# A change to a kernel

A Trainium2 kernel in raw Bass. Each change is traced through the code before it is run; then its result is given, and at the end why.

## The inputs

From the reference program:

~~~python
kernel_name = 'mk_macaron_d1_jaxref_r8_3621d6'
_drawn_inputs = setup_inputs
def setup_inputs(seed: int=0):
    np.random.seed(seed)
    _w = jnp.asarray
    def _L0_attn_setup():
        import jax, jax.numpy as jnp
        import numpy as np
        B, N, DE, H, DH = (2, 128, 128, 16, 64)
        DK = H * DH
        MIN_EXP = -30.0
        EPS = 0.0001
        key = jax.random.key(seed)
        ks = jax.random.split(key, 8)
        def g(i, shape, sc=1.0):
            return jax.random.normal(ks[i], shape, jnp.float32) * sc
        freqs = 10000.0 ** (-np.arange(DH // 2, dtype=np.float64) / (DH // 2))
        omega = jnp.asarray(np.tile(freqs[None, :], (H, 1)), jnp.float32)
        return {'x': g(0, (B, N, DE)), 'Wq': g(1, (DE, 2 * DK), 1.0 / np.sqrt(DE)), 'Wk': g(2, (DE, 2 * DK), 1.0 / np.sqrt(DE)), 'Wv': g(3, (DE, 2 * DK), 1.0 / np.sqrt(DE)), 'Wo': g(4, (2 * DK, DE), 1.0 / np.sqrt(2 * DK)), 'omega': omega, 'mu_raw': g(5, (H,)) - 2.0, 'sigma_raw': g(6, (H,)), 'eta_raw': jnp.ones((H,), jnp.float32), 'gamma_raw': jnp.ones((H,), jnp.float32), 'tau': jnp.ones((H,), jnp.float32), 'nu_raw': jnp.ones((H,), jnp.float32) * 4.0}
    _L0_attn_in = _L0_attn_setup()
    def _L0_ffn_setup():
        import jax, jax.numpy as jnp
        import numpy as np
        B, S, D = (4, 256, 128)
        E, K = (8, 2)
        H = 176
        key = jax.random.key(seed)
        kx, kr, k1, k2, k3 = jax.random.split(key, 5)
        s = 0.02
        return {'x': jax.random.normal(kx, (B, S, D), dtype=jnp.float32), 'w_router': jax.random.normal(kr, (E, D), dtype=jnp.float32) * s, 'w1': jax.random.normal(k1, (E, D, H), dtype=jnp.float32) * s, 'w2': jax.random.normal(k2, (E, H, D), dtype=jnp.float32) * s, 'w3': jax.random.normal(k3, (E, D, H), dtype=jnp.float32) * s}
    _L0_ffn_in = _L0_ffn_setup()
    _d = {'L0_attn_x': _L0_attn_in['x'], 'L0_attn_Wq': _L0_attn_in['Wq'], 'L0_attn_Wk': _L0_attn_in['Wk'], 'L0_attn_Wv': _L0_attn_in['Wv'], 'L0_attn_Wo': _L0_attn_in['Wo'], 'L0_attn_omega': _L0_attn_in['omega'], 'L0_attn_mu_raw': _L0_attn_in['mu_raw'], 'L0_attn_sigma_raw': _L0_attn_in['sigma_raw'], 'L0_attn_eta_raw': _L0_attn_in['eta_raw'], 'L0_attn_gamma_raw': _L0_attn_in['gamma_raw'], 'L0_attn_tau': _L0_attn_in['tau'], 'L0_attn_nu_raw': _L0_attn_in['nu_raw'], 'L0_ffn_w_router': _L0_ffn_in['w_router'], 'L0_ffn_w1': _L0_ffn_in['w1'], 'L0_ffn_w2': _L0_ffn_in['w2'], 'L0_ffn_w3': _L0_ffn_in['w3']}
    _x0 = _d['L0_attn_x']
    _d['L0_attn_x'] = jax.random.normal(jax.random.fold_in(jax.random.key(seed), 1), (8, 512, 128), dtype=_x0.dtype)
    del _x0
    return _d
def setup_inputs(seed=0):
    import zlib
    import numpy as np
    out = dict(_drawn_inputs(seed))
    spreads = {'L0_attn_eta_raw': (1.0, 0.6),
     'L0_attn_gamma_raw': (1.0, 0.6),
     'L0_attn_tau': (1.0, 0.2),
     'L0_attn_nu_raw': (4.0, 0.6)}
    factors = {'L0_ffn_w_router': 8.0, 'L0_ffn_w1': 8.0, 'L0_ffn_w2': 8.0, 'L0_ffn_w3': 8.0}
    for name, (base, spread) in spreads.items():
        noise = np.random.default_rng([zlib.crc32(name.encode()), seed]).standard_normal(out[name].shape)
        drawn = base * np.exp(spread * noise) if base else spread * noise
        out[name] = jnp.asarray(drawn.astype(out[name].dtype))
    for name, factor in factors.items():
        out[name] = (out[name] * factor).astype(out[name].dtype)
    return out
~~~

## The kernel

This version passes the check below. Parts that the changes do not touch are left out, as marked.

~~~python
from contextlib import ExitStack
import numpy as np
import concourse.bass as bass
from concourse import mybir
F32 = mybir.dt.float32
F32R = mybir.dt.float32r
ALU = mybir.AluOpType
ACT = mybir.ActivationFunctionType
AX = mybir.AxisListType
P = 128
D = 128
B, N = 8, 512
TILES = N // P
TT = B * TILES
H, DH = 16, 64
NE, FH = 8, 176
HC = NE * FH // P
# ... lines 18 to 37 left out
def mm3(pe, out, lhs, rhs, start, stop):
    pe.matmul(out, lhs[1], rhs[0], start=start, stop=False)
    pe.matmul(out, lhs[0], rhs[1], start=False, stop=False)
    return pe.matmul(out, lhs[0], rhs[0], start=False, stop=stop)
# ... lines 42 to 59 left out
def dense_phase(nc, s, layer):
    first, last_phase = layer == 0, layer == 1
    tag = f"_d{layer}"
    with ExitStack() as ctx:
        sb = lambda name, shape, dt=F32: ctx.enter_context(nc.sbuf_tensor(name + tag, shape, dt))
        sem = lambda name: s.D1[name] if last_phase and name in s.D1 else ctx.enter_context(nc.semaphore(name + tag))
# ... lines 66 to 83 left out
        guw_done, silu_done, gated_done, hid_done, hi_done, lo_done = (sem(n) for n in (
# ... lines 85 to 87 left out
        var_done, ln_done, root_done, rstd_done, dve = (sem(n) for n in (
            "var_done", "ln_done", "root_done", "rstd_done", "dve"))
        xn_dve, xn_act, xt_done, xhi_done, xlo_done = (sem(n) for n in (
# ... lines 91 to 93 left out
        if first:
# ... lines 95 to 115 left out
            ang_done, turns_done, wrap_done, abs_done, cos_done, sin_done, trig_out = (sem(n) for n in (
# ... lines 117 to 125 left out
        SLOTS = B * HC
# ... lines 127 to 161 left out
        def _(sp):
            if first:
                x_d = s.x.rearrange("b (i p) d -> p (b i) d", p=P)
                def load_x(q):
                    sp.dma_start(s.x_sb[:, q * 8:(q + 1) * 8, :], x_d[:, q * 8:(q + 1) * 8, :]).then_inc(x_in[q], 16)
# ... lines 167 to 188 left out
                sp.wait_ge(cos_done, 4)
# ... lines 190 to 196 left out
                for q, table in enumerate((1, 2, 2, 1)):
                    rows = slice(q * DH // 2, (q + 1) * DH // 2)
                    sp.dma_start(s.cos0[rows, :], s.trig_d[0, 0]).then_inc(s.S["trig_in0"], 16)
                    sp.dma_start(s.sin0[rows, :], s.trig_d[table, 0]).then_inc(s.S["trig_in0"], 16)
# ... lines 201 to 207 stand in the diff
                    sp.dma_start(s.out.rearrange("b (i p) d -> p b i d", p=P)[:, c],
                                 s.x_sb[:, c * TILES:(c + 1) * TILES, :]).then_inc(stored, 16)
                sp.wait_ge(stored, 16 * B)
# ... lines 211 to 217 stand in the diff
                    pe.wait_ge(xlo_done, j)
                for q in range(TILES):
                    last = pe.transpose(bank[:, q * P:(q + 1) * P], xn[:, j % 2, q], s.ident[:])
                last.then_inc(xt_done, 1)
            def route(b):
                g = group_of(b)
                both = scratch(g)[0]
                pe.wait_ge(xlo_done, b + 1)
                if g > 0:
                    pe.wait_ge(hid_done, LOGIT_AT[GROUPS[g][0]] // HC * HC)
                for q in range(TILES):
                    toks = slice((b * TILES + q) * P, (b * TILES + q + 1) * P)
                    out = both[:, (b - GROUPS[g][0]) * TILES + q]
                    pe.matmul(out.rearrange("p a e -> p (a e)"), s.xT[0][:, toks], s.wr[:],
                              start=True, stop=False)
                    last = pe.matmul(out[:, 0], s.xT[1][:, toks], s.wr[:, 0:NE], start=False, stop=True)
                last.then_inc(logit_done, 1)
            def spread(b):
# ... lines 236 to 240 left out
                if b in REFINED and (first or b < 3):
                    pe.wait_ge(rstd_done, REFINED[b])
# ... lines 243 to 246 left out
            def products(e):
                c, k, par = e // HC, e % HC, e % 2
                hid_cols = slice(k * P, (k + 1) * P)
                up_cols = slice((HC + k) * P, (HC + k + 1) * P)
                toks = slice(c * N, (c + 1) * N)
                xT = (s.xT[0][:, toks], s.xT[1][:, toks])
                if k == 0:
                    pe.wait_ge(xlo_done, c + 1)
                if first and c == 0:
                    pe.wait_ge(w13_lo, 1 + sum(k >= lo for lo, hi in PIECES[1:]))
                wait(pe, silu_done, e - 1)
                mm3(pe, g_bank[par], tuple(w[:, hid_cols] for w in s.w13), xT, True, True)
                wait(pe, gated_done, e - 1)
                mm3(pe, u_bank[par], tuple(w[:, up_cols] for w in s.w13), xT, True, True).then_inc(guw_done, 1)
            def down(e):
                c, k, par = e // HC, e % HC, e % 2
                if first and c == 0:
                    pe.wait_ge(w2_lo, 1 + sum(k >= lo for lo, hi in PIECES2[1:]))
                pe.wait_ge(lo_done, e + 1)
                if k == 0:
                    wait(pe, x_done, c - 1)
                    pe.wait_ge(xlo_done, turned_before(e))
                mm3(pe, y_bank[c % 2], tuple(w[:, k * P:(k + 1) * P] for w in s.w2s),
                    (hid_hi[:, par], hid_lo[:, par]), k == 0, k == HC - 1).then_inc(y_slot, 1)
            def turn_y(c):
                pe.wait_ge(y_out, c + 1)
# ... lines 273 to 278 stand in the diff
                for k in range(4):
                    last = pe.transpose(value_bank(g)[:, k * P:(k + 1) * P], wv_raw[:, g * 4 + k], s.ident[:])
                last.then_inc(wv_t, 1)
# ... lines 282 to 287 left out
            if first:
# ... lines 289 to 297 left out
            for e in range(SLOTS):
# ... lines 299 to 315 left out
                if e in VALUE_AT:
                    value_turn(VALUE_AT.index(e))
                if e - 2 in VALUE_AT:
# ... lines 319 to 339 stand in the diff
                par = e % 2
                a.wait_ge(guw_done, e + 1)
                wait(a, gated_done, e - 1)
                a.activation(silu[:, par], g_bank[par], ACT.Silu).then_inc(silu_done, 1)
            def copy_out(c):
                a.wait_ge(y_slot, (c + 1) * HC)
                wait(a, y_turned, c)
                a.activation(yT[:], y_bank[c % 2], ACT.Copy, scale=0.5).then_inc(y_out, 1)
            def root(n, b0, b1):
                nc.scalar.preload_act_table_set("natural_log_exp_and_others")
                a.wait_ge(var_done, n + 1)
                a.activation(root_y[:, tiles(b0, b1)], var[:, tiles(b0, b1)], ACT.Ln).then_inc(ln_done, 1)
                a.wait_ge(ln_done, n + 1)
                a.activation(root_y[:, tiles(b0, b1)], root_y[:, tiles(b0, b1)], ACT.Exp,
                             scale=-0.5).then_inc(root_done, 1)
            def normalise(j, q0, q1):
                b = j % B
                if q0 == 0:
                    wait(a, xt_done, j - 1)
                for q in range(q0, q1):
                    t = b * TILES + q
                    last = a.activation(xn[:, j % 2, q], s.x_sb[:, t, :], ACT.Identity,
                                        bias=shift[:, t:t + 1], scale=rstd[:, t:t + 1])
                if q1 == TILES:
                    last.then_inc(xn_act, 1)
            def high(j, bank):
                b = j % B
                a.wait_ge(xt_done, j + 1)
                a.activation(s.xT[0][:, b * N:(b + 1) * N], bank, ACT.Copy).then_inc(xhi_done, 1)
# ... lines 369 to 384 left out
            def angles(g):
                a.wait_ge(angle_in, 32)
                a.activation(angle[:, g], t_row[:], ACT.Identity, scale=omega[:, g:g + 1]).then_inc(ang_done, 1)
# ... lines 388 to 390 left out
            def sine(g, out, scale):
                a.wait_ge(wrap_done, 6 * (g + 1))
                a.activation(out[:, g], angle[:, g], ACT.Sin, scale=scale).then_inc(sin_done, 1)
            def cosine(g):
                a.wait_ge(abs_done, g + 1)
                a.activation(cos_t[:, g], cos_t[:, g], ACT.Sin, bias=half_pi[:], scale=-1.0).then_inc(cos_done, 1)
            if first:
                nc.scalar.preload_act_table_set("natural_log_exp_and_others")
                a.wait_ge(sm_e, 1)
                a.activation(sc[:, 0, 0:H], head_in[:, 0], ACT.Exp, scale=-1.0).then_inc(sm_ln, 1)
                a.activation(sc[:, 2], sc[:, 1], ACT.Exp, scale=-1.0).then_inc(sm_ln, 1)
# ... lines 402 to 408 left out
                a.wait_ge(rstd_done, 1)
# ... lines 410 to 422 left out
            for e in range(SLOTS):
# ... lines 424 to 440 left out
                if first and e == 2:
                    root(1, 2, 5)
                if e in EXP_AT:
                    if first or e == EXP_AT[1]:
                        root(EXP_AT.index(e) + 1, *((5, B), (0, 3))[EXP_AT.index(e) - 1])
                    exponentials(EXP_AT.index(e))
                if first and e == 72:
                    root(4, 3, 6)
                for j0, table in ((0, TURN_AT), (B, AGAIN_AT)):
                    b = at(table, e + 2)
                    if b is not None:
                        a.wait_ge(rstd_done, (2 if b < 5 else 3) if j0 == 0 else 4 + b // 3)
# ... lines 453 to 456 left out
                if first and e == 83:
                    a.wait_ge(s.S["w_in"], 16)
                    a.activation(s.wqk0[0], s.wqk_raw, ACT.Copy).then_inc(s.S["w_hi"], 1)
                for g in range(4 if first else 0):
# ... lines 461 to 476 left out
                    a.wait_ge(wp_mm, g + 1)
                    a.activation(s.wp[0][:, g * N:(g + 1) * N], value_bank(g), ACT.Copy).then_inc(wp_hi, 1)
            if first:
# ... lines 480 to 489 stand in the diff
                cols = slice(PIECES[n][0] * P, PIECES[n][1] * P)
                halves = tuple(w[:].rearrange("p (a c) -> p a c", a=2)[:, :, cols] for w in s.w13)
                g.wait_ge(w13_hi, n + 1)
                g.tensor_tensor(halves[1], w13_raw[:, :, cols], halves[0].bitcast(F32),
                                ALU.subtract).then_inc(w13_lo, 1)
            def down_low(n):
                cols = slice(PIECES2[n][0] * P, PIECES2[n][1] * P)
                g.wait_ge(w2_hi, n + 1)
                g.tensor_tensor(s.w2s[1][:, cols], w2_raw[:, cols], s.w2s[0][:, cols].bitcast(F32),
                                ALU.subtract).then_inc(w2_lo, 1)
            if first:
# ... lines 501 to 505 left out
            for e in range(SLOTS):
# ... lines 507 to 509 left out
                g.tensor_tensor(hid_lo[:, par], hid[:, par], hid_hi[:, par].bitcast(F32),
                                ALU.subtract).then_inc(lo_done, 1)
        @block.vector
        def _(v):
# ... lines 514 to 519 left out
            def moments(b):
                v.wait_ge(x_in[b // 2], 16)
                for t in range(b * TILES, (b + 1) * TILES):
                    last = v.bn_stats(stats[:, t, :], s.x_sb[:, t, :])
                last.then_inc(stats_raw, 1)
            def aggregate(b0, b1):
                v.wait_ge(stats_raw, b1)
                for t in range(b0 * TILES, b1 * TILES):
                    last = v.bn_aggr(s.mv[:, t, :], stats[:, t, :])
                step(last)
            def variance(b0, b1):
                ts(var[:, tiles(b0, b1)], s.mv[:, tiles(b0, b1), 1], LN_EPS, None, ALU.add).then_inc(var_done, 1)
            def refine(n, b0, b1, bank):
# ... lines 533 to 535 left out
                v.wait_ge(root_done, n + 1)
# ... lines 537 to 542 left out
                tt(shift[:, at_], mean, rstd[:, at_], ALU.mult).then_inc(rstd_done, 1)
            def normalise(j, q0, q1):
# ... lines 545 to 549 left out
                last.then_inc(xn_dve, 1)
            def low(j, bank):
                b = j % B
                cols = slice(b * N, (b + 1) * N)
                v.wait_ge(xhi_done, j + 1)
                tt(s.xT[1][:, cols], bank, s.xT[0][:, cols].bitcast(F32), ALU.subtract).then_inc(xlo_done, 1)
# ... lines 556 to 559 left out
            def route_gap(g):
# ... lines 561 to 566 left out
                tt(gap[:, 0:n], logits, wide(sm[:, 0, 0:n], n), ALU.subtract).then_inc(gap_done, 1)
# ... lines 568 to 599 left out
            def gate(e):
                par = e % 2
                v.wait_ge(silu_done, e + 1)
                tt(gated[:, par], u_bank[par], silu[:, par], ALU.mult).then_inc(gated_done, 1)
            def weigh(e):
                c, k, par = e // HC, e % HC, e % 2
                if k == 0:
                    v.wait_ge(wb_done, c + 1)
                v.wait_ge(gated_done, e + 1)
                wait(v, lo_done, e - 1)
                tt(hid[:, par], w_bank[c % 2], gated[:, par], ALU.mult).then_inc(hid_done, 1)
# ... lines 611 to 691 left out
            if first:
# ... lines 693 to 701 left out
                tt(s.wr[:, NE:2 * NE], wr_raw[:], s.wr[:, 0:NE].bitcast(F32), ALU.subtract).then_inc(wr_lo, 1)
                refine(0, 0, 2, w_bank[0])
                v.wait_ge(rstd_done, 1)
# ... lines 705 to 722 left out
            for e in range(SLOTS):
# ... lines 724 to 794 left out
                for g in range(4):
                    if e == (28, 40, 61, 72)[g]:
                        cols = slice(g * N, (g + 1) * N)
                        v.wait_ge(wp_hi, g + 1)
                        tt(s.wp[1][:, cols], value_bank(g), s.wp[0][:, cols].bitcast(F32), ALU.subtract).then_inc(wp_lo, 1)
# ... lines 800 to 819 left out
                if e == 85:
                    v.wait_ge(s.S["w_hi"], 1)
                    tt(s.wqk0[1], s.wqk_raw, s.wqk0[0].bitcast(F32), ALU.subtract).then_inc(s.S["w_lo"], 1)
            if first:
# ... lines 824 to 826 left out
                v.wait_ge(s.S["qk_done"], 1)
                tt(two(s.by_sin), two(s.pQK[:]), both(s.sin0), ALU.mult).then_inc(s.S["bs_done"], 1)
                tt(two(s.by_cos), two(s.pQK[:]), both(s.cos0), ALU.mult).then_inc(s.S["cos_done"], 1)
            add_out(B - 1)
def attention_phase(nc, s):
    PAIRS = H * B
    with ExitStack() as ctx:
        sb = lambda name, shape, dt=F32: ctx.enter_context(nc.sbuf_tensor(name, shape, dt))
        sem = lambda name: ctx.enter_context(nc.semaphore(name))
# ... lines 836 to 842 left out
        squares, rot, knorm, u, z = s.squares, s.rot, s.knorm, s.u, s.z
# ... lines 844 to 852 left out
        S = s.S
        trig_in = (S["trig_in0"], S["trig_in1"])
        block = ctx.enter_context(nc.Block())
        both = lambda t: t[:].unsqueeze(1).broadcast_to([P, 2, N])
# ... lines 857 to 867 left out
        def live(i, r):
            return not isinstance(i, int) or 0 <= i * 16 + r < PAIRS
# ... lines 870 to 874 left out
        D = s.D1
# ... lines 876 to 888 left out
        def _(sp):
            def load(i, off):
                h, par = i * 2 + off, off % 2
                wait(sp, S["w_lo"], h)
                apart(sp, S["sp_passed"])
                wait(sp, S["cos_done"], (h - 1) * B)
# ... lines 895 to 900 left out
            def a_step(i, r):
                c = r + 2
                if live(i, c):
# ... lines 904 to 907 left out
                    sp.dma_start(crossed[0:DH, :], by_sin[DH:P, :]).then_inc(S["crossed_in"], 16)
                    sp.dma_start(crossed[DH:P, :], by_sin[0:DH, :]).then_inc(S["crossed_in"], 16)
# ... lines 910 to 913 left out
        def _(pe):
# ... lines 915 to 922 left out
            def norms(i, r):
                n = i * 16 + r
                wait(pe, S["sq_done"], n + 1)
                wait(pe, S["norm_done"], n)
                wait(pe, S["qn_done"], n)
                if n == PAIRS - 1:
                    pe.wait_ge(D["rstd_done"], 1)
                if live(i, r - 2) and parity(r - 2) == 0:
                    wait(pe, S["val_done"], values_made(i, r - 2))
                pe.matmul(s.p6[:], s.ones[:], squares[:, N:2 * N], start=True, stop=True).then_inc(S["kn_done"], 1)
# ... lines 933 to 935 left out
                last.then_inc(S["q2_done"], 1)
            def project(i, r):
                n, par, b = i * 16 + r, parity(r), r % B
                if b == 0:
                    wait(pe, S["w_hi"], i * 2 + r // B + 1)
                    wait(pe, S["w_lo"], i * 2 + r // B + 1)
                wait(pe, S["sq_done"], n)
                if n in (6, 7):
                    pe.wait_ge(S["late_lo"], n - 5)
                toks = slice(b * N, (b + 1) * N)
                for j in range(2):
                    last = mm3(pe, s.pQK[:, j * N:(j + 1) * N], tuple(w[:, j * P:(j + 1) * P] for w in wqk[par]),
                               (s.xT[0][:, toks], s.xT[1][:, toks]), True, True)
                last.then_inc(S["qk_done"], 1)
            def turn(i, r):
                n = i * 16 + r
                wait(pe, S["exp_done"], n + 1)
                for k, (half, _) in enumerate(HALVES):
                    if live(i, r + 1):
                        wait(pe, S["t_done"], 2 * (n + 1) + k + 1)
                    for col in range(half.start, half.stop, P):
                        last = pe.transpose(s.pS[:, col:col + P], z[:, col:col + P], s.ident[:])
                last.then_inc(S["tr_done"], 1)
            def values(i, r):
                b = r % B
                if live(i, r + 1):
                    wait(pe, S["qn_done"], i * 16 + r + 2)
                    wait(pe, S["norm_done"], i * 16 + r + 2)
                wo = tuple(w[:, bass.ds((i * 2 + r // B) * P, 2 * P)] for w in s.wp)
                for J in range(TILES):
                    t = slice((b * TILES + J) * P, (b * TILES + J + 1) * P)
                    last = mm3(pe, s.pV[:, 2 * J * P:2 * (J + 1) * P], (s.xT[0][:, t], s.xT[1][:, t]), wo, True, True)
                last.then_inc(S["v_done"], 1)
            def turn_x(j):
                pe.wait_ge(S["late_xn"], j + 1)
                wait(pe, S["late_lo"], j)
                for q in range(TILES):
# ... lines 973 to 979 stand in the diff
                    last = pe.transpose(head_x[j][:, q * P:(q + 1) * P], s.xn1[:, j, q], s.ident[:])
                last.then_inc(D["xt_done"], 1)
            def head_route(b):
                pe.wait_ge(D["xlo_done"], b + 1)
                pe.wait_ge(S["norm_done"], PAIRS)
                for q in range(TILES):
                    t = b * TILES + q
                    toks = slice(t * P, (t + 1) * P)
                    pe.matmul(both_logits[:, t].rearrange("p a e -> p (a e)"), s.xT[0][:, toks], s.wr[:],
                              start=True, stop=False)
                    last = pe.matmul(both_logits[:, t, 0], s.xT[1][:, toks], s.wr[:, 0:NE], start=False, stop=True)
                last.then_inc(D["logit_done"], 1)
            def head_products(bank):
                pe.wait_ge(D["xlo_done"], 2)
                xT = (s.xT[0][:, 0:N], s.xT[1][:, 0:N])
                for j, cols in enumerate((slice(0, P), slice(HC * P, (HC + 1) * P))):
                    last = mm3(pe, bank[:, j * N:(j + 1) * N], tuple(h[:, cols] for h in s.w13), xT, True, True)
                last.then_inc(D["guw_done"], 1)
            def head_products_next(bank):
                pe.wait_ge(S["trc_done"], PAIRS)
                xT = (s.xT[0][:, 0:N], s.xT[1][:, 0:N])
                for j, cols in enumerate((slice(P, 2 * P), slice((HC + 1) * P, (HC + 2) * P))):
                    last = mm3(pe, bank[:, j * N:(j + 1) * N], tuple(h[:, cols] for h in s.w13), xT, True, True)
                last.then_inc(D["guw_done"], 1)
            def head_spread():
                pe.wait_ge(D["wexp_dve"], 1)
                for q in range(TILES):
                    last = pe.transpose(s.p5[:, q * P:(q + 1) * P],
                                        s.wexp1[:, 0, q].rearrange("p e j -> p (e j)"), s.ident[:])
                last.then_inc(D["wb_done"], 1)
            def weigh(i, r):
                n = i * 16 + r
                if n == 0:
                    pe.wait_ge(S["late_lo"], 2)
                wait(pe, S["trc_done"], n + 1)
                wait(pe, S["acc_done"], n)
                wait(pe, S["val_done"], values_made(i, r))
                val = val_even[r % B % 3] if parity(r) == 0 else val_odd[r % B]
                turned = probT[r % 2]
                for I in range(TILES):
                    for J in range(I + 1):
                        last = pe.matmul(s.p7[:, I * P:(I + 1) * P], turned[:, OFF[I] + J * P:OFF[I] + (J + 1) * P],
                                         val[:, J * P:(J + 1) * P], start=(J == 0), stop=(J == I))
                last.then_inc(S["av_done"], 1)
            def a_step(i, r):
                n = i * 16 + r
# ... lines 1026 to 1053 stand in the diff
            steps(nc.tensor, a_step)
        @block.scalar
        def _(a):
            def build(part, i, off):
                h, par = i * 2 + off, off % 2
                if part == EXP:
                    a.wait_ge(S["w_in"], h * 16 + 16)
                    wait(a, S["qk_done"], (h - 1) * B)
                    a.activation(wqk[par][0][:], wqk_raw[:], ACT.Copy).then_inc(S["w_hi"], 1)
                    a.wait_ge(S["arg_done"], h + 1)
                    a.activation(decay[par][:], decay[par][:], ACT.Exp).then_inc(S["decay_done"], 1)
                elif part == LN:
# ... lines 1066 to 1069 left out
                    a.activation(lam[par][:], decay2[:], ACT.Ln, bias=hp[par][:, A_PLUS_B:A_PLUS_B + 1],
                                 scale=hp[par][:, NEG_A:NEG_A + 1]).then_inc(S["lnv_done"], 1)
            def soften(i, r):
                n = i * 16 + r
                wait(a, S["rinv_done"], n - 3)
                for k, (_, pieces) in enumerate(HALVES):
                    a.wait_ge(S["zred_done"], 2 * n + k + 1)
                    for I in pieces:
                        last = a.activation(z[:, span(I)], z[:, span(I)], ACT.Exp, bias=nmax[:, I:I + 1], scale=-1.0,
                                            accum_out=rsum[:, r % 4, I:I + 1])
                last.then_inc(S["exp_done"], 1)
            def key_norms(i, r):
                n, par = i * 16 + r, parity(r)
                wait(a, S["kn_done"], n + 1)
                wait(a, S["ek_done"], n)
                a.activation(knorm[:], s.p6[:], ACT.Identity,
                             bias=hp[par][:, NEG_NU_A:NEG_NU_A + 1]).then_inc(S["norm_done"], 1)
# ... lines 1087 to 1099 left out
            def logs(i, r):
                n, par = i * 16 + r, parity(r)
                for k, (half, _) in enumerate(HALVES):
                    a.wait_ge(S["relu_done"], 2 * n + k + 1)
                    a.activation(u[:, half], u[:, half], ACT.Ln, bias=hp[par][:, U_MIN:U_MIN + 1]).then_inc(S["ln_done"], 1)
            def square(i, r):
                n = i * 16 + r
                wait(a, S["cos_done"], n + 1)
                wait(a, S["q2_done"], n)
                a.activation(squares[:], s.pQK[:], ACT.Square).then_inc(S["sq_done"], 1)
            def values_out(i, r):
                a.wait_ge(S["v_done"], values_made(i, r))
                if live(i, r - 3):
# ... lines 1113 to 1117 left out
            def late_root():
# ... lines 1119 to 1121 left out
                a.activation(s.late_root, s.late_root, ACT.Exp, scale=-0.5).then_inc(S["late_root"], 1)
            def late_normalise(j):
                a.wait_ge(S["late_rstd"], 1)
                for q in range(TILES):
                    k = j * TILES + q
                    last = a.activation(late_xn[j][:, q * P:(q + 1) * P], s.x_sb[:, 6 * TILES + k, :], ACT.Identity,
                                        bias=s.late_shift[:, k:k + 1], scale=s.late_rstd[:, k:k + 1])
                last.then_inc(S["late_xn"], 1)
            def late_high(j):
                a.wait_ge(S["late_xt"], j + 1)
                a.activation(s.xT[0][:, (6 + j) * N:(7 + j) * N], s.p7[:], ACT.Copy).then_inc(S["late_hi"], 1)
            def head_root(n, b0, b1):
                at_ = slice(b0 * TILES, b1 * TILES)
                a.wait_ge(D["var_done"], n + 1)
# ... lines 1136 to 1148 stand in the diff
            def a_step(i, r):
                n = i * 16 + r
                if live(i, r - 1):
                    soften(i, r - 1)
                if n == PAIRS - 3:
                    head_root(0, 0, 2)
                if n == PAIRS:
                    a.wait_ge(D["gap_done"], 1)
                    a.activation(s.e_s1[:, pair], s.gap1[:, pair], ACT.Exp).then_inc(D["exp_done"], 1)
# ... lines 1158 to 1165 stand in the diff
                    late_normalise(0)
                    late_normalise(1)
                if live(i, r):
                    clamp(i, r)
                if live(i, r - 1):
                    turned_out(i, r - 1)
                if live(i, r):
# ... lines 1173 to 1177 left out
                        build(part, i, building(part, i, r))
                if live(i, r + 2):
                    square(i, r + 2)
                if live(i, r) and parity(r) == 0:
# ... lines 1182 to 1192 stand in the diff
                    a.activation(s.silu1[:, 0], s.pQK[:, 0:N], ACT.Silu).then_inc(D["silu_done"], 1)
            steps(nc.scalar, a_step)
        @block.gpsimd
        def _(g):
# ... lines 1197 to 1202 left out
            def rotate(i, r):
                n = i * 16 + r
                wait(g, S["cos_done"], n + 1)
                wait(g, S["crossed_in"], 32 * (n + 1))
                wait(g, S["s_done"], n)
                g.tensor_tensor(rot[:], by_cos[:], crossed[:], ALU.add).then_inc(S["rot_done"], 1)
            def spread(i, r):
# ... lines 1210 to 1213 left out
                for I in ORDER:
                    last = g.tensor_tensor(ek[:, span(I)], decay[par][:, span(I)], knorm[:, 0:(I + 1) * P], ALU.mult)
                last.then_inc(S["ek_done"], 1)
            def a_step(i, r):
                if live(i, r + 1):
# ... lines 1219 to 1226 left out
        def _(v):
# ... lines 1228 to 1234 left out
            def build_weights(i, off):
                h, par = i * 2 + off, off % 2
                v.wait_ge(S["w_hi"], h + 1)
                wait(v, S["qk_done"], (h - 1) * B)
                v.tensor_tensor(wqk[par][1][:], wqk_raw[:], wqk[par][0][:].bitcast(F32),
                                ALU.subtract).then_inc(S["w_lo"], 1)
# ... lines 1241 to 1246 left out
            def peaks(i, r):
# ... lines 1248 to 1251 left out
                for k, (_, pieces) in enumerate(HALVES):
                    v.wait_ge(S["ln_done"], 2 * n + k + 1)
# ... lines 1254 to 1259 left out
            def distances(i, r):
                n, par = i * 16 + r, parity(r)
                wait(v, S["s_done"], n + 1)
                wait(v, S["ek_done"], n + 1)
                v.scalar_tensor_tensor(s.pS[:, 0:SW], s.pS[:, 0:SW], -2.0, ek[:], ALU.mult, ALU.add).then_inc(S["w_done"], 1)
                wait(v, S["w_done"], n + 1)
                wait(v, S["zred_done"], 2 * n)
                for half, _ in HALVES:
                    v.tensor_tensor(u[:, half], s.pS[:, half], decay[par][:, half], ALU.mult).then_inc(S["t_done"], 1)
            def query_norms(i, r):
                n, par = i * 16 + r, parity(r)
                wait(v, S["q2_done"], n + 1)
                wait(v, S["relu_done"], 2 * (n - 1))
                v.tensor_scalar(qnorm[:, r % 2, :], s.p5[:, 0:TILES], hp[par][:, NEG_NU_A:NEG_NU_A + 1], None,
                                ALU.subtract).then_inc(S["qn_done"], 1)
# ... lines 1275 to 1296 left out
            def turn_parts(i, r):
                n, par = i * 16 + r, parity(r)
                wait(v, S["qk_done"], n + 1)
                wait(v, trig_in[par], (i + r // 16) * 128 + 128)
                wait(v, S["crossed_in"], 32 * n)
                v.tensor_tensor(two(by_sin[:]), two(s.pQK[:]), both(sin[par]), ALU.mult).then_inc(S["bs_done"], 1)
                wait(v, S["rot_done"], n)
                v.tensor_tensor(two(by_cos[:]), two(s.pQK[:]), both(cos[par]), ALU.mult).then_inc(S["cos_done"], 1)
            def late_moments():
# ... lines 1306 to 1313 left out
                v.tensor_scalar(s.late_var, s.mv[:, LATE, 1], LN_EPS, None, ALU.add).then_inc(S["late_var"], 1)
            def late_refine():
# ... lines 1316 to 1326 left out
                v.tensor_scalar(mean, s.mv[:, LATE, 0], -1.0, None, ALU.mult).then_inc(S["late_step"], 1)
                v.wait_ge(S["late_step"], 6)
                v.tensor_tensor(s.late_shift, mean, s.late_rstd, ALU.mult).then_inc(S["late_rstd"], 1)
            def late_low(j):
                cols = slice((6 + j) * N, (7 + j) * N)
                v.wait_ge(S["late_hi"], j + 1)
                v.tensor_tensor(s.xT[1][:, cols], s.p7[:], s.xT[0][:, cols].bitcast(F32),
                                ALU.subtract).then_inc(S["late_lo"], 1)
            def head_variance(b0, b1):
                at_ = slice(b0 * TILES, b1 * TILES)
                v.wait_ge(S["mv_done"], b1)
                v.tensor_scalar(s.var1[:, at_], s.mv[:, at_, 1], LN_EPS, None, ALU.add).then_inc(D["var_done"], 1)
# ... lines 1339 to 1343 left out
            def head_refine():
                t, mean = s.p5[:, N - 4 * TILES:N - 2 * TILES], s.p5[:, N - 2 * TILES:N]
                v.wait_ge(D["root_done"], 1)
                step(v.tensor_copy(t, s.root1[:, pair]))
                step(v.tensor_tensor(t, t, s.root1[:, pair], ALU.mult))
                step(v.tensor_tensor(t, t, s.var1[:, pair], ALU.mult))
                step(v.tensor_scalar(t, t, -0.5, 1.5, ALU.mult, ALU.add))
# ... lines 1351 to 1356 stand in the diff
                v.tensor_tensor(s.xT[1][:, cols], head_x[j], s.xT[0][:, cols].bitcast(F32),
                                ALU.subtract).then_inc(D["xlo_done"], 1)
            prio = s.prio[:].unsqueeze(1).broadcast_to([P, 2 * TILES, NE])
            top = s.sm1[:, 0:3, pair]
            def head_gap():
                v.wait_ge(D["logit_done"], 2)
                step(v.tensor_copy(s.second1[:, pair], both_logits[:, :, 1]))
                step(v.tensor_tensor(logits, both_logits[:, :, 0], s.second1[:, pair], ALU.add))
                step(v.tensor_reduce(top[:, 0], logits, AX.X, ALU.max))
                v.tensor_tensor(s.gap1[:, pair], logits, wide(top[:, 0]), ALU.subtract).then_inc(D["gap_done"], 1)
            def head_first():
                step(v.tensor_tensor(pick, logits, wide(top[:, 0]), ALU.is_equal))
                step(v.tensor_tensor(pick, pick, prio, ALU.mult))
                step(v.tensor_reduce(top[:, 1], pick, AX.X, ALU.max))
                step(v.tensor_tensor(pick, pick, wide(top[:, 1]), ALU.is_equal))
                v.wait_ge(D["gap_done"], 1)
                step(v.scalar_tensor_tensor(rest, pick, -HIGHEST, s.gap1[:, pair], ALU.mult, ALU.add))
# ... lines 1374 to 1380 left out
            def head_weights():
# ... lines 1382 to 1387 left out
                v.wait_ge(S["rot_done"], PAIRS)
                v.tensor_copy(s.wexp1[:, 0], s.w1_[:, 0:TILES].unsqueeze(3).broadcast_to(
                    [P, TILES, NE, P // NE])).then_inc(D["wexp_dve"], 1)
            def a_step(i, r):
                if i == 0 and r == 0:
                    late_refine()
                n = i * 16 + r
                if n == PAIRS:
# ... lines 1396 to 1410 stand in the diff
                    turn_parts(i, r + 2)
                if live(i, r - 1):
                    inverse(i, r - 1)
# ... lines 1414 to 1423 left out
                if i == 0 and r in (0, 1):
                    late_low(r)
                if n == PAIRS - 4:
# ... lines 1427 to 1437 stand in the diff
def program(nc, args, out):
    with ExitStack() as ctx:
        sb = lambda name, shape, dt=F32: ctx.enter_context(nc.sbuf_tensor(name, shape, dt))
# ... lines 1441 to 1443 left out
        s.x_sb = sb("x_sb", [P, TT, D])
        s.xT = [sb(f"xT_{h}", [P, B * N], F32R) for h in ("hi", "lo")]
        s.mv = sb("mv", [P, TT, 2])
# ... lines 1447 to 1452 left out
        s.ones = sb("ones", [P, P])
# ... lines 1454 to 1457 left out
        s.pQK = ps("pQK", [P, 2 * N])
        s.pV = ps("pV", [P, 2 * N])
        s.p5, s.p6, s.p7 = s.pV[:, 0:N], s.pV[:, N:2 * N], ps("p7", [P, N])
# ... lines 1461 to 1467 left out
        s.wqk0 = [sb(f"wqk0_{h}", [P, 2 * P], F32R)[:] for h in ("hi", "lo")]
# ... lines 1469 to 1471 left out
        s.by_sin, s.by_cos, s.crossed, s.squares, s.rot = (part(2 * N) for _ in range(5))
        s.u, s.z, s.knorm = part(SW), part(SW), part(N)
        names = ("w_in trig_in0 trig_in1 w_hi w_lo hp_done arg_done decay_done decay2_done lnv_done lam0_done "
                 "lam_done qk_done bs_done crossed_in cos_done sq_done rot_done norm_done q2_done qn_done kn_done "
                 "ek_done s_done w_done t_done relu_done ln_done zred_done exp_done v_done "
# ... lines 1477 to 1483 stand in the diff
        s.xn1 = part(2 * N).rearrange("p (j q t) -> p j q t", j=2, q=TILES)
        at[0] = SW
        s.var1, s.root1, s.rstd1, s.shift1 = (part(TT) for _ in range(4))
# ... lines 1487 to 1533 left out
~~~

## The check

Each version is built for the chip and then run in the instruction-level simulator with its race detector on. The run must end, and the outputs must be finite and agree with the reference within bounds. A version can fail by a data race, a semaphore race, a deadlock, NaN or inf, wrong values, a read of memory that it has not written, or a refusal by the build. The simulator fills memory that was never written with NaN and refuses most reads of bytes that still belong to an earlier tile.

## Change 1, to the kernel above

~~~diff
--- before.py
+++ after.py
@@ -201,7 +201,6 @@
                 sp.wait_ge(s.S["bs_done"], 1)
                 sp.dma_start(s.crossed[0:DH, :], s.by_sin[DH:P, :]).then_inc(s.S["crossed_in"], 16)
                 sp.dma_start(s.crossed[DH:P, :], s.by_sin[0:DH, :]).then_inc(s.S["crossed_in"], 16)
-                sp.wait_ge(s.S["crossed_in"], 32)
             else:
                 for c in range(B):
                     sp.wait_ge(x_done, c + 1)
@@ -211,7 +210,7 @@
         @block.tensor
         def _(pe):
             def turn_x(j, bank):
-                pe.wait_ge(xn_act, j + 1)
+                pe.wait_ge(xn_act, j + 1 if first else j - 1)
                 if j < 2:
                     pe.wait_ge(xn_dve, j + 1)
                 else:
@@ -273,6 +272,13 @@
                 for k in range(TILES):
                     last = pe.transpose(y_bank[c % 2][:, k * P:(k + 1) * P], yT[:, k * P:(k + 1) * P], s.ident[:])
                 last.then_inc(y_turned, 1)
+            def first_projection(b):
+                toks = slice(b * N, (b + 1) * N)
+                pe.wait_ge(xlo_done, B + b + 1)
+                for j in range(2):
+                    last = mm3(pe, s.pQK[:, j * N:(j + 1) * N], tuple(h[:, j * P:(j + 1) * P] for h in s.wqk0),
+                               (s.xT[0][:, toks], s.xT[1][:, toks]), True, True)
+                last.then_inc(s.S["qk_done"], 1)
             def value_turn(g):
                 pe.wait_ge(wvo_in, 32)
                 pe.wait_ge(hid_done, VALUE_AT[g] // HC * HC)
@@ -319,21 +325,26 @@
                     value_product(VALUE_AT.index(e - 2))
                 if e + 2 < SLOTS:
                     products(e + 2)
+                if first and e == SLOTS - 1:
+                    pe.wait_ge(gated_done, SLOTS)
+                    pe.wait_ge(s.S["w_hi"], 1)
+                    pe.wait_ge(s.S["w_lo"], 1)
+                    first_projection(0)
                 if e > 0:
                     down(e - 1)
                 if c > 0 and k == TURN:
                     turn_y(c - 1)
-            if first:
-                pe.wait_ge(gated_done, SLOTS)
-                pe.wait_ge(xlo_done, B + 1)
-                pe.wait_ge(s.S["w_hi"], 1)
-                pe.wait_ge(s.S["w_lo"], 1)
-                for j in range(2):
-                    last = mm3(pe, s.pQK[:, j * N:(j + 1) * N], tuple(h[:, j * P:(j + 1) * P] for h in s.wqk0),
-                               (s.xT[0][:, 0:N], s.xT[1][:, 0:N]), True, True)
-                last.then_inc(s.S["qk_done"], 1)
             down(SLOTS - 1)
             turn_y(B - 1)
+            if first:
+                pe.wait_ge(s.S["sq_done"], 1)
+                pe.wait_ge(s.S["cos_done"], 1)
+                first_projection(1)
+                pe.matmul(s.p6[:], s.ones[:], s.squares[:, N:2 * N], start=True, stop=True).then_inc(s.S["kn_done"], 1)
+                for I in range(TILES):
+                    last = pe.matmul(s.p5[:, I:I + 1], s.squares[:, I * P:(I + 1) * P], s.ones[:, 0:1],
+                                     start=True, stop=True)
+                last.then_inc(s.S["q2_done"], 1)
         @block.scalar
         def _(a):
             def do_silu(e):
@@ -480,10 +491,9 @@
                 nc.scalar.preload_act_table_set("natural_log_exp_and_others")
                 a.wait_ge(s.S["arg_done"], 1)
                 a.activation(s.decay0, s.decay0, ACT.Exp).then_inc(s.S["decay_done"], 1)
-            copy_out(B - 1)
-            if first:
                 a.wait_ge(s.S["cos_done"], 1)
                 a.activation(s.squares, s.pQK[:], ACT.Square).then_inc(s.S["sq_done"], 1)
+            copy_out(B - 1)
         @block.gpsimd
         def _(g):
             def weights_low(n):
@@ -973,7 +983,7 @@
                     last = pe.transpose(s.p7[:, q * P:(q + 1) * P], late_xn[j][:, q * P:(q + 1) * P], s.ident[:])
                 last.then_inc(S["late_xt"], 1)
             def head_turn(j):
-                pe.wait_ge(D["xn_act"], j + 1)
+                pe.wait_ge(D["xn_dve"], j + 1)
                 pe.wait_ge(S["sq_done"], PAIRS)
                 pe.wait_ge(S["cos_done"], PAIRS)
                 for q in range(TILES):
@@ -1026,28 +1036,26 @@
                 if live(i, r):
                     scores(i, r)
                 if n == PAIRS - 1:
-                    head_route(0)
-                    head_route(1)
-                if live(i, r + 1):
+                    head_turn(0)
+                    head_turn(1)
+                if live(i, r + 1) and (i, r) != (0, -1):
                     norms(i, r + 1)
-                if live(i, r + 2):
+                if live(i, r + 2) and (i, r) != (0, -1):
                     project(i, r + 2)
                 if i == 0 and r in (0, 1):
                     turn_x(r)
-                if n == PAIRS - 2:
-                    head_turn(0)
-                if n == PAIRS:
-                    weigh(i, r - 2)
-                if live(i, r - 1):
+                if live(i, r - 1) and n != PAIRS:
                     turn(i, r - 1)
-                if n == PAIRS - 2:
-                    head_turn(1)
                 if live(i, r) and parity(r) == 0:
                     values(i, r)
+                if live(i, r - 2):
+                    weigh(i, r - 2)
+                if n == PAIRS - 1:
+                    head_route(0)
+                    head_route(1)
                 if n == PAIRS:
                     head_products(s.pQK)
-                elif live(i, r - 2):
-                    weigh(i, r - 2)
+                    turn(i, r - 1)
                 if n == PAIRS + 1:
                     head_spread()
                     head_products_next(s.pS)
@@ -1136,13 +1144,6 @@
                 a.activation(s.root1[:, at_], s.var1[:, at_], ACT.Ln).then_inc(D["ln_done"], 1)
                 a.wait_ge(D["ln_done"], n + 1)
                 a.activation(s.root1[:, at_], s.root1[:, at_], ACT.Exp, scale=-0.5).then_inc(D["root_done"], 1)
-            def head_normalise(j):
-                a.wait_ge(D["rstd_done"], 1)
-                for q in range(TILES):
-                    t = j * TILES + q
-                    last = a.activation(s.xn1[:, j, q], s.x_sb[:, t, :], ACT.Identity,
-                                        bias=s.shift1[:, t:t + 1], scale=s.rstd1[:, t:t + 1])
-                last.then_inc(D["xn_act"], 1)
             def head_high(j):
                 a.wait_ge(D["xt_done"], j + 1)
                 a.activation(s.xT[0][:, j * N:(j + 1) * N], head_x[j], ACT.Copy).then_inc(D["xhi_done"], 1)
@@ -1158,8 +1159,9 @@
                     head_root(1, 2, 5)
                 if live(i, r + 1):
                     key_norms(i, r + 1)
-                if n == PAIRS - 2:
-                    head_normalise(1)
+                if n == PAIRS - 1:
+                    head_high(0)
+                    head_high(1)
                 if i == 0 and r == -1:
                     build(LN, 0, 0)
                 if i == 0 and r == 0:
@@ -1182,11 +1184,6 @@
                     values_out(i, r)
                 if i == 0 and r == -1:
                     late_root()
-                if n == PAIRS - 3:
-                    head_normalise(0)
-                if n == PAIRS - 2:
-                    head_high(0)
-                    head_high(1)
                 if n == PAIRS:
                     nc.scalar.preload_act_table_set("silu_and_others")
                     a.wait_ge(D["guw_done"], 1)
@@ -1351,6 +1348,14 @@
                 step(v.tensor_tensor(s.rstd1[:, pair], t, s.root1[:, pair], ALU.mult))
                 step(v.tensor_scalar(mean, s.mv[:, pair, 0], -1.0, None, ALU.mult))
                 v.tensor_tensor(s.shift1[:, pair], mean, s.rstd1[:, pair], ALU.mult).then_inc(D["rstd_done"], 1)
+            def head_normalise():
+                v.wait_ge(D["rstd_done"], 1)
+                for j in range(2):
+                    for q in range(TILES):
+                        t = j * TILES + q
+                        last = v.tensor_scalar(s.xn1[:, j, q], s.x_sb[:, t, :], s.mv[:, t, 0:1], s.rstd1[:, t:t + 1],
+                                               ALU.subtract, ALU.mult)
+                    last.then_inc(D["xn_dve"], 1)
             def head_low(j):
                 cols = slice(j * N, (j + 1) * N)
                 v.wait_ge(D["xhi_done"], j + 1)
@@ -1396,15 +1401,18 @@
                     accumulate(i, r - 3)
                 if live(i, r - 1):
                     peaks(i, r - 1)
+                if live(i, r):
+                    distances(i, r)
                 if n == PAIRS - 1:
                     head_low(0)
                     head_low(1)
-                if live(i, r):
-                    distances(i, r)
                 if live(i, r + 1):
                     query_norms(i, r + 1)
                 if live(i, r - 3) and n != PAIRS:
                     accumulate(i, r - 3)
+                if n == PAIRS:
+                    head_gap()
+                    head_first()
                 if isinstance(i, int) and (H - 1) * B <= i * 16 + r - 3 < PAIRS:
                     moments(r - 3, i * 16 + r - 3)
                 if live(i, r + 2):
@@ -1427,11 +1435,11 @@
                     head_variance(0, 2)
                 if n == PAIRS - 3:
                     head_refine()
+                if n == PAIRS - 2:
+                    head_normalise()
                 if n == PAIRS - 1:
                     head_variance(2, 5)
-                    head_gap()
-                    head_first()
-                if n == PAIRS:
+                if n == PAIRS + 1:
                     head_second()
                     head_weights()
             steps(nc.vector, a_step)
@@ -1477,7 +1485,7 @@
                  "val_done tr_done trc_done av_done rinv_done acc_done stat_done dve_passed pool_passed sp_passed "
                  "late_stat late_mv late_var late_ln late_root late_rstd late_step late_xn late_xt late_hi late_lo mv_done")
         s.S = {n: ctx.enter_context(nc.semaphore(n)) for n in names.split()}
-        names = ("guw_done silu_done var_done ln_done root_done rstd_done xn_act xt_done xhi_done xlo_done "
+        names = ("guw_done silu_done var_done ln_done root_done rstd_done xn_dve xt_done xhi_done xlo_done "
                  "logit_done gap_done exp_done w_done wexp_dve wb_done head_step")
         s.D1 = {n: ctx.enter_context(nc.semaphore(n + "_d1")) for n in names.split()}
         at[0] = 0
~~~

### Trace

1. Hunks in order.
   - SP, layer 0: drops the wait on `crossed_in` ≥ 32.
   - Dense `turn_x`: the `xn_act` threshold in layer 1 goes from `j + 1` to `j - 1`.
   - Dense PE: `first_projection(b)` is added. Its call 0 moves ahead of `down(86)`. Call 1 and the pair-0 norms (`p6`, `p5`, `kn_done`, `q2_done`) follow `turn_y(7)`.
   - Dense ACT: the square moves ahead of `copy_out(7)`.
   - Attention PE: `head_turn` waits `xn_dve`; head turns, routes, weigh and turn are reordered; norms and project are skipped at (0, -1).
   - Attention ACT: `head_normalise` goes, and `head_high` moves to n = 127.
   - Attention DVE: `head_normalise` is new at n = 126, `head_low` follows `distances`, gap/first move to 128, second/weights to 129.
   - `s.D1` holds `xn_dve` in place of `xn_act`.

2. `crossed_in`. Can pair 1 overwrite `by_sin` or mix increments before pair 0's two DMAs land? `turn_parts` for n = 1 has `wait(v, S["crossed_in"], 32 * n)`, so `by_sin` is rewritten only after 32. `rotate` for n = 0 waits 32 before reading `crossed`. The SP waits for pair 1 are left out. The full 32 means both DMAs landed, which is the Trainium skill's DMA rule on completion counts.

3. `xn_act` in layer 1. `sem` takes a D1 semaphore only `if last_phase and name in s.D1`, so `xn_act` is now local and starts at 0. The attention phase turned j = 0, 1. ACT `normalise(2, ..)` raises it to 1, and `turn_x(2)` needs 2 - 1 = 1. For j = 7 it needs 6, the sixth increment. `xn_dve` in layer 1 is waited on only for j < 2, where no turn remains on the printed design.

4. `first_projection(0)` at e = 87. SLOTS = 8·11 = 88. It waits `gated_done` 88, `w_hi` 1, `w_lo` 1, `xlo_done` 9. Can these depend on `down(86)`, now behind it?
   - `products(87)` was issued at e = 85; silu 87 needs `gated_done` 86 plus `guw_done` 88; gate 87 needs silu 88.
   - `weigh(86)` needs `lo_done` 86, meaning slot 85, whose two-deep buffers were freed by `down(83)`. `weigh(87)` needs `lo_done` 87, slot 86, freed by `down(84)`.
   - `w_hi` is ACT at e == 83 and `w_lo` is DVE at e == 85.
   None reaches `down(86)`. The old position also ran without a y-bank wait while `down(87)` continued accumulating, so pQK and `y_bank` are already separate in use.

5. Dense tail cycle check.
   - PE: projection 0 → `down(86)`, `down(87)` → `turn_y(7)` on `y_out` 8.
   - DVE: `qk_done` 1 → by_sin, by_cos (`cos_done` 1) → `add_out(7)`.
   - ACT: `cos_done` 1 → square (`sq_done` 1) → `copy_out(7)` on `y_slot` 88.
   - PE then: `sq_done` 1, `cos_done` 1, projection 1.
   `cos_done` comes before `add_out(7)` on DVE, so it does not need `turn_y`. No loop closes.

6. Does projection 1 overwrite pQK under a reader? Readers are DVE by_sin and by_cos and the ACT square. `cos_done` 1 covers both DVE ops, since the Trainium skill's PSUM page calls VectorE's queue strict FIFO; `sq_done` 1 covers ACT. `xlo_done` 10 means j = 9, that is chunk 1 of the new x; late code handles only chunks 6 and 7.

7. Norm matmuls write `p6` and `p5` in the dense phase, beside `add_out(7)`, which still reads `y_bank[1]`. Is either bank p5 or p6? Bank definitions are left out.
   - Printed uses give evidence: `head_products(s.pQK)` supplies slot 0's gate and up, `head_products_next(s.pS)` slot 1's in pS columns 0 to 2N, and `head_spread` writes `s.p5` for `wb_done`, so p5 serves as `w_bank[0]`.
   - Routing in `both_logits` waits `norm_done`, the p6 reader, while dense route scratch waits `hid_done`, a `w_bank` rule. That makes the last pS bank `w_bank[1]` the natural reading and leaves p6 and p7 for y.
   Under it, readers include `weigh` on p5 (`lo_done` 88 before `down(87)`) and, on p6, earlier high/low, `copy_out` and `add_out` work (`sq_done`, `cos_done`). This remains inference.

8. `s.ones` is now read in the dense phase. Its memset is left out; it is declared in `program`, like the identity. Nothing printed settles the order. `s.squares` was already written in the dense tail, so its bytes are free there; PE's read waits `sq_done` 1.

9. Attention start. At (0, -1) the skipped calls are `norms` for pair 0 and `project` for pair 1. The dense tail gives `kn_done` 1, `q2_done` 1, `qk_done` 2, exactly their increments. `key_norms` for pair 0 needs `kn_done` 1; `square` for pair 1 needs `cos_done` 2 and `q2_done` 1; `turn_parts` for pair 1 needs `qk_done` 2. At (0, 0) norms and project resume with pairs 1 and 2.

10. DVE `head_normalise` at n = 126. (x - mean)·rstd equals the removed x·rstd - mean·rstd. Scalars `mv[:, t, 0:1]` and `rstd1` are both fp32 [P, 1], legal together. Chunks 0 and 1 are accumulated as pairs 120 and 121 by n = 124, and `head_variance(0, 2)` waited `mv_done` 2. `rstd_done` 1 covers `rstd1`. Are prior users of the xn1 bytes on ACT ordered before this write? `head_refine` waited `root_done`, an ACT increment at n = 125, later than the earlier ACT work. The PE read waits `xn_dve` 1 and 2.

11. n = 127.
   - PE: scores(127), both head turns, turn(126), weigh(125), routes.
   - ACT: soften(126), head_high (`xt_done` 1, 2), clamp, turned_out(126).
   - DVE: peaks(126), distances(127), head_low, accumulate(124).
   turn(126) needs `t_done` from distances(127), ahead of head_low. weigh(125) needs accumulate(124), which follows head_low; that needs only head_high and the turns, issued before weigh. Routes need `xlo_done` 2. In the old DVE order head_low preceded distances; with turns first, the new order also resolves.

12. n = 128, 129. PE runs weigh(126), on accumulate(125) which DVE does first, then head_products, then turn(127) on `exp_done` 128. ACT softens 127 after peaks(127), then waits `gap_done`; DVE head_gap follows peaks and needs `logit_done` 2 from n = 127. turned_out(127) comes afterwards and needs turn(127), which head_products does not block, since `xlo_done` 2 is met. That wait also frees the head transposes before pQK is overwritten. At 129 weigh(127) needs accumulate(126), DVE's first item, and `head_spread` waits `wexp_dve`.

13. Weighing. No printed line shows a fault; counts agree across the phase boundary and the reordered tail has no cycle. The riskiest accesses are the dense norm matmuls into p5/p6 and their read of `s.ones`. `pe.wait_ge(s.S["sq_done"], 1)` and `pe.wait_ge(s.S["cos_done"], 1)` close earlier readers, leaving hidden bank aliasing with `add_out(7)` or a late memset as the residual risk. The forecast is a pass, with a data race as the alternative.

Verdict before the run: it passes the check (chance of passing: 76 in 100).

### Result

The version passed the check. It also gave the right result on a Trainium2 chip.

## Why change 1 passed

A near version failed with a data race:

~~~text
PsumBankConflict: PSUM bank conflict (core 0): Activation READ(pV) and the earlier PE WRITE(pV) both use PSUM bank 6, partitions 0-31, and nothing orders them: the earlier instruction is PE instruction #1026 and engine Activation is only synchronized with PE instructions through #1025.
Prior Instruction I-4435 :  PE Matmult wait:S[sq_done]>=1 out=[dt.float32@pV_set+512:[[1024, 128], [1, 512]]] in=[dt.float32@early_set+7808:[[12416, 128], [1, 512]], dt.float32@ones_set:[[128, 128], [1, 128]]] start_tensor_calc=True stop_tensor_calc=True tile_size=(128, 128) tile_position=(0, 0)  update:S[kn_done]++1
[cut]
~~~

From that version to this one (the hunks that bear on the fault; 9 others are left out):

~~~diff
--- before.py
+++ after.py
@@ -1037,26 +1037,24 @@
                     scores(i, r)
                 if n == PAIRS - 1:
-                    head_route(0)
-                    head_route(1)
-                if live(i, r + 1):
+                    head_turn(0)
+                    head_turn(1)
+                if live(i, r + 1) and (i, r) != (0, -1):
                     norms(i, r + 1)
-                if live(i, r + 2):
+                if live(i, r + 2) and (i, r) != (0, -1):
                     project(i, r + 2)
                 if i == 0 and r in (0, 1):
                     turn_x(r)
-                if n == PAIRS - 2:
-                    head_turn(0)
-                if n == PAIRS:
-                    weigh(i, r - 2)
-                if live(i, r - 1):
+                if live(i, r - 1) and n != PAIRS:
                     turn(i, r - 1)
-                if n == PAIRS - 2:
-                    head_turn(1)
                 if live(i, r) and parity(r) == 0:
                     values(i, r)
+                if live(i, r - 2):
+                    weigh(i, r - 2)
+                if n == PAIRS - 1:
+                    head_route(0)
+                    head_route(1)
                 if n == PAIRS:
                     head_products(s.pQK)
-                elif live(i, r - 2):
-                    weigh(i, r - 2)
+                    turn(i, r - 1)
                 if n == PAIRS + 1:
                     head_spread()
~~~

Pair 0's norms moved into the dense tail, which already issues `kn_done` and `q2_done` once, and pair 1's projection, which brings `qk_done` to 2. The easiest break is doing that work again at (0, -1). `if live(i, r + 1) and (i, r) != (0, -1):` and the same guard on `project` keep each done once.

The near version lacks that guard: its hunk shows plain `if live(i, r + 1):` before `norms(i, r + 1)`. The message's PE write is to `pV_set+512`, which is `s.p6`, with `wait:S[sq_done]>=1` and `kn_done`++1. That fits `norms` for pair 0, where the `sq_done` wait stands before the `p6` matmul; in the dense tail the projection stands between them. The ACT read is likely `key_norms` for pair 0: `wait(a, S["kn_done"], n + 1)` asks for 1, already supplied by the dense matmul, so it does not cover the repeat. Hence "only synchronized with PE instructions through #1025", against a write that is #1026.

The rule is in the message and in the Trainium skill's PSUM page: two engines may not touch one bank and quadrant unordered. In this version the key-norm matmul into `p6` runs only once before that read, so `kn_done` 1 means exactly that matmul.

The trace in hindsight. Step 9 decided it: the calls skipped at (0, -1) match the dense tail's increments, `kn_done` 1, `q2_done` 1, `qk_done` 2.

Step 4 has wrong counts. "`weigh(86)` needs `lo_done` 86, meaning slot 85": `wait(v, lo_done, e - 1)` gives 85, so slots up to 84. "`weigh(87)` needs `lo_done` 87, slot 86": the value is 86, slot 85. The true waits are weaker, so the conclusion stands.

Step 7's bank assignments were inference, and step 8's memset of `s.ones` rested on left-out lines. The passing run shows no conflict or unwritten read there; the chip run gave the right result but names no bank. Step 10's byte reuse for `s.xn1` also rests partly on a left-out layout.

To carry over. When a pipeline's first trip is moved into an earlier phase, check that the later loop skips exactly those calls. A repeated increment lets a reader pass on the first write while the second write to the same PSUM bank is unordered.
